# A change to a kernel

A Trainium2 kernel in Tile for eight cores. Each change is traced through the code before it is run; then its result is given, and at the end why.

## The inputs

From the reference program:

~~~python
kernel_name = 'mk_adj_preln_d1_adj_r2_39692c'
_drawn_inputs = setup_float32
def setup_float32(seed: int=0):
    np.random.seed(seed)
    _w = jnp.asarray
    def _rec_inputs():
        import jax
        import jax.numpy as jnp
        _gk = jax.random.key(0)
        x = -0.001547 + 1.001 * jax.random.normal(jax.random.fold_in(_gk, 1), (64, 128, 128), jnp.float32)
        _w = (1.0 + jnp.arange(128, dtype=jnp.float32)) ** (-0.5)
        _w = _w / _w.mean()
        _pij = jnp.clip(0.125 * _w[:, None] * _w[None, :], 0.0, 1.0)
        _a = jax.random.uniform(jax.random.fold_in(_gk, 2), (64, 128, 128)) < _pij
        _a = jnp.logical_or(_a, jnp.swapaxes(_a, -1, -2))
        _a = jnp.logical_or(_a, jnp.eye(128, dtype=bool))
        _af = _a.astype(jnp.float32)
        _af = _af * jax.random.uniform(jax.random.fold_in(_gk, 3), (64, 128, 128), jnp.float32, 0.05, 4.99997)
        adj = _af
        return (x, adj)
    x, adj = _rec_inputs()
    def _L0_gnn_setup():
        import jax, jax.numpy as jnp
        import numpy as np
        B, N, NAB, NF, NG = (8, 128, 128, 128, 64)
        CUTOFF = 5.0
        LN2 = float(np.log(2.0))
        def ssp(x):
            return jax.nn.softplus(x) - LN2
        key = jax.random.key(0)
        ks = jax.random.split(key, 12)
        r = jax.random.normal(ks[0], (B, N, NAB), dtype=jnp.float32)
        e = jax.random.uniform(ks[1], (B, N, N), dtype=jnp.float32) * CUTOFF
        A = (jax.random.uniform(ks[2], (B, N, N)) < 0.3).astype(jnp.float32)
        s = 0.05
        W1 = jax.random.normal(ks[3], (NF, NG), dtype=jnp.float32) * s
        b1 = jnp.zeros((NF,), jnp.float32)
        W2 = jax.random.normal(ks[4], (NF, NF), dtype=jnp.float32) * s
        b2 = jnp.zeros((NF,), jnp.float32)
        Wa = jax.random.normal(ks[5], (NF, NAB), dtype=jnp.float32) * s
        Wd1 = jax.random.normal(ks[6], (NAB, NF), dtype=jnp.float32) * s
        bd1 = jnp.zeros((NAB,), jnp.float32)
        Wd2 = jax.random.normal(ks[7], (NAB, NAB), dtype=jnp.float32) * s
        bd2 = jnp.zeros((NAB,), jnp.float32)
        return {'r': r, 'e': e, 'A': A, 'W1': W1, 'b1': b1, 'W2': W2, 'b2': b2, 'Wa': Wa, 'Wd1': Wd1, 'bd1': bd1, 'Wd2': Wd2, 'bd2': bd2}
    _L0_gnn_all = _L0_gnn_setup()
    _L0_gnn_in = {k: v for k, v in _L0_gnn_all.items() if k in ('W1', 'b1', 'W2', 'b2', 'Wa', 'Wd1', 'bd1', 'Wd2', 'bd2')}
    del _L0_gnn_all
    return {'x': x, 'adj': adj, 'L0_gnn_W1': _L0_gnn_in['W1'], 'L0_gnn_b1': _L0_gnn_in['b1'], 'L0_gnn_W2': _L0_gnn_in['W2'], 'L0_gnn_b2': _L0_gnn_in['b2'], 'L0_gnn_Wa': _L0_gnn_in['Wa'], 'L0_gnn_Wd1': _L0_gnn_in['Wd1'], 'L0_gnn_bd1': _L0_gnn_in['bd1'], 'L0_gnn_Wd2': _L0_gnn_in['Wd2'], 'L0_gnn_bd2': _L0_gnn_in['bd2']}
def setup_float32(seed=0):
    import zlib
    import numpy as np
    out = dict(_drawn_inputs(seed))
    spreads = {'L0_gnn_b1': (0.0, 0.1),
     'L0_gnn_b2': (0.0, 0.1),
     'L0_gnn_bd1': (0.0, 0.346),
     'L0_gnn_bd2': (0.0, 0.1)}
    factors = {}
    for name, (base, spread) in spreads.items():
        noise = np.random.default_rng([zlib.crc32(name.encode()), seed]).standard_normal(out[name].shape)
        drawn = base * np.exp(spread * noise) if base else spread * noise
        out[name] = jnp.asarray(drawn.astype(out[name].dtype))
    for name, factor in factors.items():
        out[name] = (out[name] * factor).astype(out[name].dtype)
    return out
def setup_inputs():
    return {k: jnp.asarray(v).astype(jnp.bfloat16) for k, v in setup_float32(0).items()}
~~~

## The kernel

This version passes the check below.

~~~python
import contextlib
import math
import numpy as np
import ml_dtypes
from concourse import mybir
import concourse.bass as bass
AF = mybir.ActivationFunctionType
OP = mybir.AluOpType
BF = mybir.dt.bfloat16
F32 = mybir.dt.float32
I32 = mybir.dt.int32
ET = mybir.EngineType
NB = 8
LN2 = math.log(2.0)
WIDTH = 5.0 / 63.0
GSCALE = math.sqrt(0.5) / WIDTH
MAGIC = 8388608.0
CH = 7
NG = 5
NS = NG * CH
NV = NG * 128
def input_shard_spec():
    return {
        "x": (("core_a", "core_b", "hbm"), None, None),
        "adj": (("core_a", "core_b", "hbm"), None, None),
    }
def kernel(tc, ins, outs):
    nc = tc.nc
    x, adj = ins["x"], ins["adj"]
    out = outs[0]
    bf = ml_dtypes.bfloat16
    ar = np.arange(128)
    cst_np = np.zeros((128, 128 * 9), np.float32)
    cst_np[:, 0:128] = np.eye(128)
    cst_np[:, 128:256] = (ar[:, None] <= ar[None]) - 256.0 * np.eye(128)
    cst_np[:, 256:384] = ar[:, None] < ar[None]
    cst_np[0, 384:512] = ar
    cst_np[0, 512:768] = -16.0
    cst_np[:, 768:896] = 1.0
    ln2_hi = float(np.float32(-LN2).astype(bf))
    cst_np[:, 896:1024] = ln2_hi
    cst_np[:, 1024:1152] = -LN2 - ln2_hi
    cst_d = nc.inline_tensor(cst_np.astype(bf), name="cst_bf")
    fc_np = np.zeros((128, 8), np.float32)
    fc_np[:, 0:NG] = 16.0 * (7 - 128.0 * np.arange(NG)[None])
    fc_np[:, NG] = -GSCALE * WIDTH * (ar % 64)
    fc_d = nc.inline_tensor(fc_np, name="cst_f32")
    sel_np = np.zeros((128, 2 * CH, 64), np.float32)
    for k in range(2 * CH):
        sel_np[(k // CH) * 8 + k % CH, k, :] = 1.0
    sel_d = nc.inline_tensor(sel_np.reshape(128, 2 * CH * 64).astype(bf), name="cst_sel")
    PARTS = ((0,), (1, 2), (3, 4))
    with (
        tc.sbuf_pool(name="const", bufs=1) as cp,
        tc.sbuf_pool(name="scat", bufs=36) as sp,
        tc.sbuf_pool(name="hbuf", bufs=3) as hp,
        tc.psum_pool(name="psA", bufs=2) as psA,
        tc.psum_pool(name="psZ", bufs=3) as psZ,
        tc.psum_pool(name="psY", bufs=1) as psY,
        tc.manual_schedule(engines={ET.PE, ET.Activation, ET.DVE, ET.Pool}),
        contextlib.ExitStack() as stack,
    ):
        early = stack.enter_context(contextlib.ExitStack())
        ep = early.enter_context(tc.sbuf_pool(name="early", bufs=1))
        wp = early.enter_context(tc.sbuf_pool(name="work", bufs=1))
        kp = early.enter_context(tc.sbuf_pool(name="keys", bufs=8))
        warm = cp.tile([128, 1], BF, name="warm")
        nc.vector.memset(warm[:], 0.0)
        adjN = cp.tile([128, NB, 128], BF, name="adjN")
        nc.sync.dma_start(out=adjN[:], in_=adj.rearrange("b i j -> i b j"))
        cst = cp.tile([128, 1152], BF, name="cst")
        nc.scalar.dma_start(out=cst[:], in_=cst_d[:, :])
        fc = cp.tile([128, 8], F32, name="fc")
        nc.scalar.dma_start(out=fc[:], in_=fc_d[:, :])
        nc.scalar.activation(warm[:], warm[:], AF.Derivative_Erf)
        xN = ep.tile([128, NB, 128], BF, name="xN")
        nc.sync.dma_start(out=xN[:], in_=x.rearrange("b i j -> i b j"))
        sel = ep.tile([128, 2 * CH * 64], BF, name="sel")
        nc.gpsimd.dma_start(out=sel[:], in_=sel_d[:, :])
        wraw = ep.tile([128, 5, 128], BF, name="wraw")
        nc.sync.dma_start(out=wraw[:, 0, 0:64], in_=ins["L0_gnn_W1"][:, :])
        nc.sync.dma_start(out=wraw[:, 0, 64:128], in_=ins["L0_gnn_W1"][:, :])
        for n, k in enumerate(("W2", "Wa", "Wd1", "Wd2")):
            nc.sync.dma_start(out=wraw[:, n + 1, :], in_=ins["L0_gnn_" + k][:, :])
        bcol = cp.tile([128, 2], BF, name="bcol")
        for n, k in enumerate(("b1", "bd1")):
            nc.sync.dma_start(out=bcol[:, n : n + 1], in_=ins["L0_gnn_" + k].rearrange("(p o) -> p o", o=1))
        brow = cp.tile([1, 2, 128], BF, name="brow")
        for n, k in enumerate(("b2", "bd2")):
            nc.sync.dma_start(out=brow[:, n, :], in_=ins["L0_gnn_" + k].rearrange("(o f) -> o f", o=1))
        xR = cp.tile([128, 2, 512], BF, name="xR")
        nc.sync.dma_start(
            out=xR[:].rearrange("p g (k e) -> p g k e", k=4),
            in_=x.rearrange("(g b) (i k) e -> (b i) g k e", g=2, k=4),
        )
        ident = cst[:, 0:128]
        Upm = cst[:, 128:256]
        Ust = cst[:, 256:384]
        rowl = cst[:, 384:512]
        rowr = cst[:, 512:768]
        ones = cst[:, 768:896]
        nln2 = (cst[:, 896:1024], cst[:, 1024:1152])
        goff = fc[:, 0:NG]
        offb = fc[:, NG : NG + 1]
        iot = ep.tile([128, NV], I32, name="iot")
        nc.gpsimd.iota(iot[:], pattern=[[1, NV]], base=0, channel_multiplier=0)
        iota = ep.tile([128, NV], F32, name="iota")
        nc.gpsimd.tensor_copy(iota[:], iot[:])
        X = [ep.tile([128, 4, 256], BF, name=f"X{gm}") for gm in range(2)]
        Pm = [cp.tile([128, NV], BF, name=f"Pm{b}") for b in range(NB)]
        aTs, dcs, sqs, chs = {}, {}, {}, {}
        def transp(gm):
            aT = aTs[gm] = psA.tile([128, 4, 128], BF, name="aT", tag="mm")
            for b4 in range(4):
                nc.tensor.transpose(aT[:, b4, :], adjN[:, 4 * gm + b4, :], ident)
        def counts(gm):
            dc = dcs[gm] = psA.tile([128, 4, 128], F32, name="dc", tag="mm")
            for b4 in range(4):
                nc.tensor.matmul(dc[:, b4, :], nz[:, 4 * gm + b4, :], Upm, start=True, stop=True)
        def chunks(gm):
            ch = chs[gm] = wp.tile([128, 4, 128], F32, name="ch")
            nc.scalar.activation(ch[:], dcs[gm][:], AF.Copy, bias=MAGIC + 52.0, scale=1.0 / CH)
        def order(gm):
            ch = chs[gm]
            nc.vector.tensor_scalar(ch[:], ch[:], MAGIC, 9.0, OP.subtract, OP.mult)
            nc.vector.tensor_tensor(X[gm][:, :, 128:256], ch[:], dcs[gm][:], OP.add)
        def square(b):
            sq = sqs[b] = wp.tile([128, NV], BF, name="sq", bufs=4)
            nc.scalar.activation(sq[:], iota[:], AF.Square, bias=nmid[:, b : b + 1], scale=2.0)
        def onehot(b):
            nc.vector.tensor_scalar(Pm[b][:], sqs[b][:], nsq[:, b : b + 1], None, OP.is_lt)
        mv = cp.tile([128, NB, 2], F32, name="mv")
        def stats(b):
            st = wp.tile([128, 6], F32, name="st", bufs=2)
            nc.vector.bn_stats(st[:], xN[:, b, :])
            nc.vector.bn_aggr(mv[:, b, :], st[:])
        nz = ep.tile([128, NB, 128], BF, name="nz")
        nc.vector.tensor_scalar(nz[:], adjN[:], 0.0, None, OP.not_equal)
        dg = psZ.tile([128, NB], F32, name="dg", tag="z")
        for b in range(NB):
            nc.tensor.matmul(dg[:, b : b + 1], nz[:, b, :], ones[:, 0:1], start=True, stop=True)
        nch = cp.tile([128, NB], F32, name="nch")
        nchb = cp.tile([128, NB], BF, name="nchb")
        nc.vector.tensor_scalar(nch[:], dg[:], float(CH // 2), 1.0 / CH, OP.add, OP.mult)
        nc.vector.tensor_scalar(nch[:], nch[:], MAGIC, None, OP.add)
        nc.vector.tensor_scalar(nchb[:], nch[:], MAGIC, None, OP.subtract)
        counts(0)
        transp(0)
        chunks(0)
        nc.scalar.copy(X[0][:, :, 0:128], aTs[0][:])
        bps = psZ.tile([128, 2, NB], F32, name="bps", tag="z")
        nc.tensor.matmul(bps[:, 0, :], Ust, nchb[:], start=True, stop=True)
        nc.tensor.matmul(bps[:, 1, :], ones, nchb[:], start=True, stop=True)
        nm1 = cp.tile([128, NB], F32, name="nm1")
        nc.vector.tensor_scalar(nm1[:], nchb[:], -1.0, None, OP.add)
        nsq = cp.tile([128, NB], F32, name="nsq")
        nc.vector.tensor_tensor(nsq[:], nchb[:], nchb[:], OP.mult)
        nmid = cp.tile([128, NB], F32, name="nmid")
        nc.vector.scalar_tensor_tensor(nmid[:], bps[:, 0, :], -2.0, nm1[:], OP.mult, OP.subtract)
        ovf = cp.tile([128, NB], F32, name="ovf")
        novf = cp.tile([128, 1], F32, name="novf")
        keep = cp.tile([128, 1], F32, name="keep")
        novi = cp.tile([128, 1], I32, name="novi")
        b16 = cp.tile([128, NB], F32, name="b16")
        nc.vector.tensor_scalar(b16[:], bps[:, 0, :], 16.0, None, OP.mult)
        rel = cp.tile([128, NB, NG], BF, name="rel")
        nc.vector.tensor_tensor(
            rel[:], b16[:].unsqueeze(2).to_broadcast([128, NB, NG]),
            goff.unsqueeze(1).to_broadcast([128, NB, NG]), OP.add,
        )
        for b in range(4):
            square(b)
        order(0)
        nc.vector.tensor_scalar(ovf[:], bps[:, 1, :], NV + 0.5, None, OP.is_gt, OP.add, accum_out=novf[:])
        nc.vector.tensor_scalar(keep[:], novf[:], 0.5, None, OP.is_lt)
        nc.vector.tensor_copy(novi[:], novf[:])
        for b in range(4):
            onehot(b)
            stats(b)
        kc = [[ep.tile([128, 4, len(p), 8], F32, name=f"kc{gm}_{n}") for n, p in enumerate(PARTS)] for gm in range(2)]
        Dm = [[cp.tile([128, 4, 128], BF, name=f"Dm{gm}_{g}") for g in range(NG)] for gm in range(2)]
        A2P = [[cp.tile([128, 4, 128], BF, name=f"A2P{gm}_{g}") for g in range(NG)] for gm in range(2)]
        eT = [[ep.tile([128, 4, 128], BF, name=f"eT{gm}_{n}") for n in range(len(PARTS))] for gm in range(2)]
        part_of = {g: (n, p.index(g)) for n, p in enumerate(PARTS) for g in p}
        keys = {}
        ACT_SQ = (10, 12, 14, 16, 18)
        def gatherA(k):
            gm, g, bp = k // 10, k % 10 // 2, k % 2
            pg = psZ.tile([128, 2, 2, 128], F32, name="pg", tag="z")
            pm = [Pm[4 * gm + 2 * bp + bb][:, 128 * g : 128 * g + 128] for bb in range(2)]
            for bb in range(2):
                nc.tensor.matmul(
                    pg[:, :, bb, :], pm[bb], X[gm][:, 2 * bp + bb, :].rearrange("p (k i) -> p k i", k=2),
                    start=bb == 0, stop=False,
                )
            for bb in range(2):
                b = 4 * gm + 2 * bp + bb
                nc.tensor.matmul(
                    pg[:, 1, bb, :], pm[bb], rel[:, b, g : g + 1].to_broadcast([128, 128]), start=False, stop=False
                )
            nc.tensor.matmul(pg[:, 1], rowl, rowr, start=False, stop=True)
            key = keys[k] = kp.tile([128, 2, 128], F32, name="key")
            kv = key[:].rearrange("p b i -> p (b i)").bitcast(BF).rearrange("p (b i t) -> p b i t", b=2, t=2)
            nc.vector.tensor_scalar(key[:].bitcast(I32), pg[:, 1].bitcast(I32), -2147483648, None, OP.bitwise_or)
            nc.scalar.copy(kv[:, :, :, 0], pg[:, 0])
            if k in ACT_SQ:
                nc.scalar.activation(A2P[gm][g][:, 2 * bp : 2 * bp + 2, :], pg[:, 0], AF.Square)
        def gatherB(k):
            gm, g, bp = k // 10, k % 10 // 2, k % 2
            n, gi = part_of[g]
            key = keys.pop(k)
            kv = key[:].rearrange("p b i -> p (b i)").bitcast(BF).rearrange("p (b i t) -> p b i t", b=2, t=2)
            for bb in range(2):
                nc.vector.max(kc[gm][n][:, 2 * bp + bb, gi, :], key[:, bb, :])
            bs = slice(2 * bp, 2 * bp + 2)
            nc.gpsimd.tensor_copy(Dm[gm][g][:, bs, :], kv[:, :, :, 1])
            if k not in ACT_SQ:
                nc.gpsimd.tensor_tensor(A2P[gm][g][:, bs, :], kv[:, :, :, 0], kv[:, :, :, 0], OP.mult)
        def etrans(gm, n):
            m = 8 * len(PARTS[n])
            pt = psZ.tile([m, 4, 128], BF, name="pt", tag="z")
            for b4 in range(4):
                ev = kc[gm][n][:, b4].rearrange("p g s -> p (g s)").bitcast(BF)
                nc.tensor.transpose(pt[:, b4, :], ev.rearrange("p (s t) -> p s t", t=2)[:, :, 0], ident)
            nc.scalar.copy(eT[gm][n][0:m], pt[:])
        def part_units(gm):
            u = []
            for n, p in enumerate(PARTS):
                u += [((gm, n, s), (gm, n, s + 1)) for s in range(0, len(p) * CH - 1, 2)]
            return u
        units = part_units(0) + [((0, 0, CH - 1), (1, 0, CH - 1))] + part_units(1)
        NU = len(units)
        G = {}
        def slot_of(t):
            gm, n, s = t
            return gm, PARTS[n][s // CH], s % CH
        def gauss(u0):
            n = min(2, NU - u0)
            pa = psA.tile([128, 2, 512], F32, name="pa", tag="mm")
            gt = cp.tile([128, 2, 512], BF, name=f"g{u0}")
            for d in range(n):
                (ga, na, sa), (gb, nb, sb) = units[u0 + d]
                G[u0 + d] = gt[:, d, :]
                if ga == gb:
                    nc.tensor.matmul(
                        pa[:, d, :], sel[:, 64 * sa : 64 * sa + 128], eT[ga][na][:].rearrange("p b v -> p (b v)"),
                        start=True, stop=True,
                    )
                else:
                    for h, (gg, nn, ss) in enumerate(units[u0 + d]):
                        nc.tensor.matmul(
                            pa[64 * h : 64 * h + 64, d, :], sel[:, 64 * ss : 64 * ss + 64],
                            eT[gg][nn][:].rearrange("p b v -> p (b v)"), start=True, stop=True,
                            tile_position=(0, 64 * h),
                        )
            nc.scalar.activation(gt[:, 0:n, :], pa[:, 0:n, :], AF.Derivative_Erf, bias=offb, scale=GSCALE)
        S = {}
        def scatter(t, eng, pool):
            gm, g, s = slot_of(t)
            st = S[t] = pool.tile([128, 4, 128], BF, name="S")
            nc.vector.tensor_scalar(st[:], Dm[gm][g][:], -1.0 - s, None, OP.is_equal)
            eng.tensor_tensor(st[:], st[:], A2P[gm][g][:], OP.mult)
        bc = cp.tile([128, 2], F32, name="bc")
        wT = cp.tile([128, 5, 128], BF, name="wT")
        W1T, W2T, WaT, Wd1T, Wd2T = (wT[:, n, :] for n in range(5))
        brep = cp.tile([128, 2, 128], F32, name="brep")
        xb = cp.tile([128, 2, 4, 128], F32, name="xb")
        rf = [cp.tile([128, 4, 128], BF, name=f"rf{gm}") for gm in range(2)]
        rfb = [cp.tile([128, 4, 128], BF, name=f"rfb{gm}") for gm in range(2)]
        A2T = [cp.tile([128, 4, 128], BF, name=f"A2T{gm}") for gm in range(2)]
        rfP = [[cp.tile([128, 4, 128], BF, name=f"rfP{gm}_{g}") for g in range(NG)] for gm in range(2)]
        sd = cp.tile([128, NB], F32, name="sd")
        vv = cp.tile([128, NB], F32, name="vv")
        r0s, psx = {}, {}
        def weights():
            wps = psZ.tile([128, 5, 128], BF, name="wps", tag="z")
            for n in range(5):
                nc.tensor.transpose(wps[:, n, :], wraw[:, n, :], ident)
            nc.scalar.activation(wT[:, 0, :], wps[:, 0, :], AF.Copy, scale=math.sqrt(math.pi) / 2.0)
            nc.scalar.copy(wT[:, 1:5, :], wps[:, 1:5, :])
        def biases():
            bpp = psZ.tile([128, 2, 128], F32, name="bpp", tag="z")
            for n, wt in enumerate((W2T, Wd2T)):
                nc.tensor.matmul(bpp[:, n, :], nln2[0], wt, start=True, stop=False)
                nc.tensor.matmul(bpp[:, n, :], nln2[1], wt, start=False, stop=False)
                nc.tensor.matmul(bpp[:, n, :], ones[0:1, :], brow[0:1, n, :], start=False, stop=True)
            nc.scalar.copy(brep[:], bpp[:])
        def rsqrt():
            nc.vector.tensor_scalar(vv[:], mv[:, :, 1], 1e-5, None, OP.add)
            nc.vector.tensor_scalar(sd[:].bitcast(I32), vv[:].bitcast(I32), 1, None, OP.logical_shift_right)
            nc.vector.tensor_scalar(sd[:].bitcast(I32), sd[:].bitcast(I32), -1.0, float(0x5F3759DF), OP.mult, OP.add)
            for _ in range(3):
                nt = wp.tile([128, NB], F32, name="nt")
                nc.gpsimd.tensor_tensor(nt[:], sd[:], sd[:], OP.mult)
                nc.gpsimd.tensor_tensor(nt[:], nt[:], vv[:], OP.mult)
                nc.gpsimd.tensor_scalar(nt[:], nt[:], -0.5, 1.5, OP.mult, OP.add)
                nc.gpsimd.tensor_tensor(sd[:], sd[:], nt[:], OP.mult)
        def normalise(gm):
            bs = slice(4 * gm, 4 * gm + 4)
            xc = wp.tile([128, 4, 128], F32, name="xc")
            nc.gpsimd.tensor_tensor(xc[:], xN[:, bs, :], mv[:, bs, 0:1].to_broadcast([128, 4, 128]), OP.subtract)
            r0 = r0s[gm] = wp.tile([128, 4, 128], BF, name="r0", bufs=2)
            nc.gpsimd.tensor_tensor(r0[:], xc[:], sd[:, bs].unsqueeze(2).to_broadcast([128, 4, 128]), OP.mult)
        def features(gm):
            pt = psZ.tile([128, 4, 128], BF, name="ptx", tag="z")
            for b4 in range(4):
                nc.tensor.transpose(pt[:, b4, :], r0s[gm][:, b4, :], ident)
            rT = psx[gm] = wp.tile([128, 4, 128], BF, name="rT", bufs=2)
            nc.scalar.activation(rT[:], pt[:], AF.Relu)
        def features2(gm):
            prf = psZ.tile([128, 4, 128], F32, name="prf", tag="z")
            for b4 in range(4):
                nc.tensor.matmul(prf[:, b4, :], psx[gm][:, b4, :], WaT, start=True, stop=True)
            nc.scalar.copy(rf[gm][:], prf[:])
        def extras(gm):
            nc.gpsimd.tensor_tensor(
                rfb[gm][:], rf[gm][:], brep[:, 0, :].unsqueeze(1).to_broadcast([128, 4, 128]), OP.mult
            )
            nc.gpsimd.tensor_tensor(A2T[gm][:], X[gm][:, :, 0:128], X[gm][:, :, 0:128], OP.mult)
        def residual(gm):
            nc.gpsimd.tensor_tensor(
                xb[:, gm], xR[:, gm].rearrange("p (k e) -> p k e", k=4),
                brep[:, 1, :].unsqueeze(1).to_broadcast([128, 4, 128]), OP.add,
            )
        def gather_rf(gm, g):
            pf = psZ.tile([128, 4, 128], F32, name="pf", tag="z")
            for b4 in range(4):
                nc.tensor.matmul(
                    pf[:, b4, :], Pm[4 * gm + b4][:, 128 * g : 128 * g + 128], rf[gm][:, b4, :], start=True, stop=True
                )
            nc.scalar.copy(rfP[gm][g][:], pf[:])
        for gm in range(2):
            for n in range(len(PARTS)):
                nc.gpsimd.memset(eT[gm][n][:], 0.0)
        nc.gpsimd.tensor_copy(bc[:], bcol[:])
        todo = {}
        def at(step, fn, *args):
            todo.setdefault(step, []).append((fn, args))
        for k in range(20):
            at(k, gatherA, k)
            at(k + 1, gatherB, k)
        for gm in range(2):
            at(10 * gm + 2, etrans, gm, 0)
            at(10 * gm + 6, etrans, gm, 1)
            at(10 * gm + 10, etrans, gm, 2)
        at(1, transp, 1)
        at(1, nc.scalar.copy, X[1][:, :, 0:128], aTs.get(1))
        for k in range(4):
            at(k, stats, 4 + k)
        at(4, rsqrt)
        at(6, normalise, 0)
        at(8, normalise, 1)
        at(2, counts, 1)
        at(3, chunks, 1)
        at(4, order, 1)
        for b in range(4):
            at(2 + b, square, 4 + b)
            at(4 + b, onehot, 4 + b)
        at(4, weights)
        at(6, biases)
        at(9, features, 0)
        at(10, features, 1)
        at(11, features2, 0)
        at(12, features2, 1)
        for s, u in zip((3, 7, 8, 9, 10, 11, 12, 13, 14, 15, 17, 18, 19, 20, 21, 22, 23, 24), range(0, NU, 2)):
            at(s, gauss, u)
        at(14, extras, 0)
        at(20, extras, 1)
        for g in range(NG):
            at(14 + 2 * g, gather_rf, 0, g)
        first = [t for u in units[:18] for t in u if t[0] == 0]
        for n, t in enumerate(first):
            at(8 + n * 16 // len(first), scatter, t, nc.gpsimd if n % 3 == 1 else nc.vector, sp)
        at(24, scatter, units[17][1], nc.gpsimd, sp)
        for step in range(25):
            for fn, args in todo.get(step, []):
                if fn == nc.scalar.copy:
                    fn(args[0], aTs[1][:])
                else:
                    fn(*args)
        yden = cp.tile([128, 2, 512], BF, name="yden")
        def dense(gm):
            yd = psY.tile([128, 4, 128], F32, name="yd", tag="y")
            for pp in range(64):
                pa = psA.tile([128, 512], F32, name="pd", tag="mm")
                for h in range(2):
                    nc.tensor.matmul(
                        pa[64 * h : 64 * h + 64, :], ident[:, 2 * pp + h : 2 * pp + h + 1].to_broadcast([128, 64]),
                        adjN[:, 4 * gm : 4 * gm + 4, :], start=True, stop=True, tile_position=(0, 64 * h),
                    )
                gd = hp.tile([128, 512], BF, name="gd", bufs=1)
                nc.scalar.activation(gd[:], pa[:], AF.Derivative_Erf, bias=offb, scale=GSCALE)
                ph = psA.tile([128, 2, 512], F32, name="phd", tag="mm")
                for h in range(2):
                    sl = slice(64 * h, 64 * h + 64)
                    nc.tensor.matmul(ph[:, h, :], W1T[sl, :], gd[sl, :], start=True, stop=True)
                hd = hp.tile([128, 2, 512], BF, name="hs", bufs=4)
                nc.scalar.activation(hd[:], ph[:], AF.Softplus, bias=bc[:, 0:1])
                for h in range(2):
                    z = psZ.tile([128, 4, 128], F32, name="zd", tag="z")
                    for b4 in range(4):
                        nc.tensor.matmul(z[:, b4, :], hd[:, h, 128 * b4 : 128 * b4 + 128], W2T, start=True, stop=True)
                    o = hp.tile([128, 4, 128], BF, name="o", bufs=8)
                    nc.vector.tensor_tensor(o[:], z[:], rf[gm][:], OP.mult)
                    for b4 in range(4):
                        i = 2 * pp + h
                        nc.tensor.matmul(
                            yd[:, b4, i : i + 1], o[:, b4, :], A2T[gm][:, b4, i : i + 1], start=True, stop=True
                        )
            q = psZ.tile([128, 4, 128], F32, name="qd", tag="z")
            for b4 in range(4):
                nc.tensor.matmul(q[:, b4, :], rfb[gm][:, b4, :], A2T[gm][:, b4, :], start=True, stop=True)
            qs = hp.tile([128, 512], F32, name="hs", bufs=4)
            nc.vector.tensor_copy(qs[:], q[:].rearrange("p b i -> p (b i)"))
            nc.vector.tensor_tensor(yden[:, gm, :], yd[:].rearrange("p b i -> p (b i)"), qs[:], OP.add)
        nc.gpsimd.memset(yden[:], 0.0)
        flag = nc.values_load(novi[0:1, 0:1], min_val=0, max_val=NB)
        with tc.If(flag > 0):
            for gm in range(2):
                dense(gm)
        early.close()
        lp = stack.enter_context(tc.sbuf_pool(name="late", bufs=1, reuse_waits="tile"))
        sp2 = stack.enter_context(tc.sbuf_pool(name="scat2", bufs=24, reuse_waits="tile"))
        every = [lp.tile([128, 8, 512], BF, name=f"every{gm}") for gm in range(2)]
        yps = {}
        cnt = {}
        fin = {}
        def ybegin(gm):
            y = yps[gm] = psY.tile([128, 4, 128], F32, name="yps", tag="y")
            for b4 in range(4):
                nc.tensor.matmul(y[:, b4, :], rfb[gm][:, b4, :], A2T[gm][:, b4, :], start=b4 == 0, stop=False)
            cnt[gm] = 0
        def w1(us):
            phs = [psA.tile([128, 2, 512], F32, name="ph", tag="mm") for u in us]
            for u, ph in zip(us, phs):
                for h in range(2):
                    sl = slice(64 * h, 64 * h + 64)
                    nc.tensor.matmul(ph[:, h, :], W1T[sl, :], G[u][sl, :], start=True, stop=True)
            for u, ph in zip(us, phs):
                hs[u] = hp.tile([128, 2, 512], BF, name="hs", bufs=4)
                nc.scalar.activation(hs[u][:], ph[:], AF.Softplus, bias=bc[:, 0:1])
        def w2(u, hs):
            res = []
            for h, t in enumerate(units[u]):
                gm, g, s = slot_of(t)
                z = psZ.tile([128, 4, 128], F32, name="z", tag="z")
                for b4 in range(4):
                    nc.tensor.matmul(z[:, b4, :], hs[:, h, 128 * b4 : 128 * b4 + 128], W2T, start=True, stop=True)
                o = hp.tile([128, 4, 128], BF, name="o", bufs=8)
                if h == 1 and u % 2 == 0:
                    zs = hp.tile([128, 4, 128], BF, name="zs", bufs=2)
                    nc.scalar.copy(zs[:], z[:])
                    nc.vector.tensor_tensor(o[:], zs[:], rfP[gm][g][:], OP.mult)
                else:
                    nc.vector.tensor_tensor(o[:], z[:], rfP[gm][g][:], OP.mult)
                res.append((t, o))
            return res
        def yacc(t, o):
            gm = t[0]
            if gm not in yps:
                ybegin(gm)
            cnt[gm] += 1
            for b4 in range(4):
                nc.tensor.matmul(
                    yps[gm][:, b4, :], o[:, b4, :], S[t][:, b4, :], start=False, stop=cnt[gm] == NS and b4 == 3
                )
        def finish(gm, stage):
            if stage == 0:
                fin["ysb"] = lp.tile([128, 4, 128], BF, name="ysb")
                nc.vector.scalar_tensor_tensor(
                    fin["ysb"][:], yps[gm][:], keep[:], yden[:, gm, :].rearrange("p (b i) -> p b i", b=4),
                    OP.mult, OP.add,
                )
            elif stage == 1:
                y1 = psZ.tile([128, 4, 128], F32, name="y1", tag="z")
                nc.tensor.matmul(y1[:], Wd1T, fin["ysb"][:], start=True, stop=True)
                fin["s"] = lp.tile([128, 4, 128], BF, name="s")
                nc.scalar.activation(fin["s"][:], y1[:], AF.Softplus, bias=bc[:, 1:2])
            elif stage == 2:
                y2 = psZ.tile([128, 4, 128], F32, name="y2", tag="z")
                sv = fin["s"][:].rearrange("p b (i k) -> p b i k", k=4)
                for k in range(4):
                    for b4 in range(4):
                        nc.tensor.matmul(
                            y2[32 * b4 : 32 * b4 + 32, k, :], sv[:, b4, :, k], Wd2T,
                            start=True, stop=True, tile_position=(0, 32 * b4),
                        )
                mine = lp.tile([128, 4, 128], BF, name=f"mine{gm}")
                nc.vector.tensor_tensor(mine[:], y2[:], xb[:, gm], OP.add)
                with tc.collective(replica_groups=[list(range(8))], shared_outs=[every[gm][:]], sems=1) as cc:
                    (recv,) = cc.sems
                    cc.remote_dma_broadcast_einops(
                        every[gm][:], mine[:].rearrange("p k e -> p (k e)"), remote_sem=recv, repeat="R p f -> S p R f"
                    )
                    cc.wait_inc(recv, 16, acquire=[every[gm][:]])
                nc.sync.dma_start(
                    out=out.rearrange("(r g b) (i k) e -> g (b i) r (k e)", r=8, g=2, k=4)[gm], in_=every[gm][:]
                )
        hs = {}
        w1([0, 1])
        pend = []
        late = []
        rest = [t for u in units[18:] for t in u]
        for u in range(NU + 2):
            now = w2(u, hs.pop(u)) if u < NU else []
            for t, o in pend:
                yacc(t, o)
            if u == 18:
                finish(0, 0)
            if u % 2 == 0 and u + 2 < NU:
                w1([v for v in (u + 2, u + 3) if v < NU])
            pend = [x for x in now if x[0][0] == 0]
            pend += late
            late = [x for x in now if x[0][0] == 1]
            if u == 19:
                finish(0, 1)
            elif u == 21:
                finish(0, 2)
            for j in range(17):
                if u == 4 + j * 14 // 10:
                    for t in rest[2 * j : 2 * j + 2]:
                        scatter(t, nc.gpsimd, sp2)
            if u % 3 == 0 and 3 <= u < 3 + 3 * NG:
                gather_rf(1, u // 3 - 1)
            if u in (6, 8):
                residual((u - 6) // 2)
        for stage in range(3):
            finish(1, stage)
~~~

## The check

Each version is built for the chip and then run in the instruction-level simulator with its race detector on. The run must end, and the outputs must be finite and agree with the reference within bounds. A version can fail by a data race, a semaphore race, a deadlock, NaN or inf, wrong values, a read of memory that it has not written, or a refusal by the build. The simulator fills memory that was never written with NaN and refuses most reads of bytes that still belong to an earlier tile. Tile gives a tile its slot at its first write; tiles of one tag take their slots in the order in which the code first writes them, while other ready work may be reordered; a deadlock over slots is found when the kernel is built.

## Change 1, to the kernel above

~~~diff
--- before.py
+++ after.py
@@ -258,8 +258,11 @@
         def scatter(t, eng, pool):
             gm, g, s = slot_of(t)
             st = S[t] = pool.tile([128, 4, 128], BF, name="S")
-            nc.vector.tensor_scalar(st[:], Dm[gm][g][:], -1.0 - s, None, OP.is_equal)
-            eng.tensor_tensor(st[:], st[:], A2P[gm][g][:], OP.mult)
+            if eng is nc.gpsimd:
+                eng.scalar_tensor_tensor(st[:], Dm[gm][g][:], -1.0 - s, A2P[gm][g][:], OP.is_equal, OP.mult)
+            else:
+                eng.tensor_scalar(st[:], Dm[gm][g][:], -1.0 - s, None, OP.is_equal)
+                eng.tensor_tensor(st[:], st[:], A2P[gm][g][:], OP.mult)
         bc = cp.tile([128, 2], F32, name="bc")
         wT = cp.tile([128, 5, 128], BF, name="wT")
         W1T, W2T, WaT, Wd1T, Wd2T = (wT[:, n, :] for n in range(5))
~~~

### Trace

1. The diff has one hunk, in `scatter`.
   - When `eng is nc.gpsimd`, two instructions (a DVE `tensor_scalar` is_equal and a Pool `tensor_tensor` mult) become one Pool `scalar_tensor_tensor`: `st = (Dm == -1.0 - s) * A2P`.
   - Otherwise both instructions go to `eng`, which is `nc.vector` at those calls.
   - It touches tag "S" in pools `sp` (36 slots) and `sp2` (24 slots), and reads `Dm` and `A2P`. No PSUM, shape or manual semaphore changes.

2. Which calls take each branch? `part_units` gives ranges of 3, 7 and 7 units per `gm`, so `units` holds 17 + 1 + 17 = 35. `first` holds 35 tiles, and those with `n % 3 == 1` (n = 1, 4, ..., 34) go to Pool, which is 12 tiles. `units[17][1]` goes to Pool, and so do all 34 tiles of `rest`. Pool therefore runs 47 of the new instructions. The other 23 tiles emit exactly the old pair on DVE.

3. Is the value the same? For s = 0 the scalar is -1.0, for s = 3 it is -4.0, and for s = 6 it is -7.0. The first operator gives 1.0 or 0.0, and the second multiplies by a bf16 `A2P` element, so the result is that element or zero. The old intermediate, 1 or 0 in bf16, was also exact. The argument order (in0, scalar, in1, op0, op1) agrees with the `nmid` line, `bps[:, 0, :], -2.0, nm1[:], OP.mult, OP.subtract`. The values agree.

4. Are the inputs written before they are read? `first` starts at step 8 with `gm` 0, g 0. `Dm[0][0]` is written by `gatherB` 0 and 1 at steps 1 and 2. At n = 17, `8 + n * 16 // len(first)` is 15, while the last `gm` 0 gather, `gatherB(9)`, is at step 10. The n = 34 tile is at step 23. `units[17][1]` is (1, 0, 6), at step 24, and it needs `gatherB(10)` and `gatherB(11)`, at steps 11 and 12. Does any early n outrun its g? g = 1 starts at n = 7, step 11, after `gatherB(3)` at step 4; g = 4 starts at n = 28, step 20. All are written first.

5. Does a Pool read after a Pool write matter? `Dm` comes from `nc.gpsimd.tensor_copy`. The Trainium skill's GPSIMD page warns that consecutive Pool instructions are no barrier between cores, but only where another core's partitions are read. Here every operand spans the same 128 partitions, so each core reads its own, and Tile generates the wait for Pool's own writes in any case. For `k in ACT_SQ`, `A2P` comes from ScalarE, and Tile generates that wait.

6. Could the first writer of "S" moving from DVE to Pool form a slot cycle? `sp` takes 35 + 1 = 36 tiles, so no slot is reused. `sp2` takes 34 tiles in 24 slots, so ten are reused. Pair j = 12 comes at u = 4 + 168 // 10 = 20 and reuses unit 18's slots. Unit 18 enters `late` at u = 18, `pend` at u = 19, and `yacc` runs at u = 20, before the scatter lines. Pair j = 13 (u = 22) needs unit 19, accumulated at 21; pair j = 16 (u = 26) needs unit 22, accumulated at 24. Every wait points back in program order, so the slots close.

7. Could Pool reach `sp2` memory while the early pools' readers still run? `early.close()` comes first, and `reuse_waits="tile"` covers the first write whichever engine makes it. The tile has one writer now instead of two, which removes a cross-engine edge.

8. Are the operands legal for Pool's memory? `st`, `Dm` and `A2P` are all SBUF bf16 `[128, 4, 128]` tiles, so the no-PSUM rule is kept.

9. Is the instruction itself legal on Pool? The kernel's Pool calls are `iota`, `memset`, `tensor_copy`, `tensor_tensor` and `tensor_scalar`. Both existing `scalar_tensor_tensor` calls, `nmid` and `ysb`, are on `nc.vector`, though both read PSUM, so their placement proves nothing. More telling is `rsqrt`, which on SBUF operands spells its Pool arithmetic as separate two-operand steps. The Trainium skill treats `scalar_tensor_tensor` under VectorE (the list of checked two-input instructions) and names no Pool form. For GPSIMD it describes `tensor_tensor`, `memset`, `tensor_copy` and `iota`. No line establishes that Pool accepts the fused form, and nothing in the code closes this question.

10. Weighing: values, ordering, slots and memory all close. The only exposure is the fused opcode on Pool, which would be met while the kernel is built, before any simulated value exists. With 47 such instructions it cannot be avoided by schedule. The forecast is a build refusal, held with moderate confidence since the printed lines do not settle it; otherwise the version would pass.

Verdict before the run: the build refuses it (chance of passing: 39 in 100).

### Result

The version was refused by the build.

~~~text
ValueError: I-527: Engine Pool is invalid for TensorScalarPtr instruction. Must be DVE. A scalar_tensor_tensor runs only on the Vector engine (DVE), and the compiler refuses the program. Use nc.vector.scalar_tensor_tensor
~~~

## Trying a fix

Step 9 left open whether Pool takes the fused form; I-527 answers: `TensorScalarPtr` on Pool is invalid, "Must be DVE". The fault is `eng.scalar_tensor_tensor`. A repair that keeps the fusion must issue it on `nc.vector`; splitting it on Pool would undo that.

~~~diff
--- before.py
+++ after.py
@@ -260,5 +260,5 @@
             st = S[t] = pool.tile([128, 4, 128], BF, name="S")
             if eng is nc.gpsimd:
-                eng.scalar_tensor_tensor(st[:], Dm[gm][g][:], -1.0 - s, A2P[gm][g][:], OP.is_equal, OP.mult)
+                nc.vector.scalar_tensor_tensor(st[:], Dm[gm][g][:], -1.0 - s, A2P[gm][g][:], OP.is_equal, OP.mult)
             else:
                 eng.tensor_scalar(st[:], Dm[gm][g][:], -1.0 - s, None, OP.is_equal)
~~~

All 47 fused instructions now go to DVE, where the `nmid` and `ysb` calls already build. The first write of each "S" tile is on DVE again, as in the passing kernel, so the slot waits point back as before. The new edge is that DVE waits for Pool's or ScalarE's `A2P`, always written earlier in program order. Both inputs start at partition 0. A second build rule on the bf16 operands is the small remaining risk. Chance of passing: 94 in 100.

The patched version passed the check.

The run confirms that the fused form builds on DVE and that its values and slots hold in the simulator; the patched version was not run on a chip. The patch cures the fault and keeps the fusion. It gives up Pool's share: 47 multiplies move to DVE. "The new edge" is new for those 47 tiles only, since the other 23 already multiplied on DVE.

## Why change 1 failed

The deciding rule comes from the build's message: a `scalar_tensor_tensor` runs only on the Vector engine. Operand shapes, memory, values and schedule play no part in the refusal. Before the change, `scatter` was protected because it made its mask with `nc.vector.tensor_scalar` and gave `eng` only a `tensor_tensor`, so no fused instruction could reach Pool.

On a chip. The build refuses this version, so no program exists and nothing reaches a chip.

The trace in hindsight. The forecast was right, and step 9 decided it. It rested partly on a guess, since it said that no line establishes whether Pool accepts the form; the message settles that doubt. The patched version passed, which bears out steps 3 and 6 on values and slots for the form on DVE.

Two steps hold false statements. In step 9, "The kernel's Pool calls are `iota`, `memset`, `tensor_copy`, `tensor_tensor` and `tensor_scalar`" leaves out `nc.gpsimd.dma_start`, which loads `sel`. That step also says that `rsqrt` writes its Pool arithmetic as "separate two-operand steps", but `nc.gpsimd.tensor_scalar(nt[:], nt[:], -0.5, 1.5, OP.mult, OP.add)` takes a tensor and two scalars and applies two operators in one instruction. In step 4, g = 1 starts at n = 6, step 10, not at "n = 7, step 11", because part 0 puts only six tiles at the front of `first`; g = 4 starts at n = 27, not n = 28, though its step 20 is right. The writes still come first, with `gatherB(3)` at step 4 and `gatherB(9)` at step 10. The refusal depends on none of these statements.

Recounted and correct: 35 units, 12 + 1 + 34 = 47 fused instructions, 23 pairs left on DVE, and pairs j = 12, 13 and 16 at u = 20, 22 and 26.

To carry over. When a change fuses two instructions into one on another engine, check that the engine accepts that very instruction; here `scalar_tensor_tensor` is for DVE only, although `tensor_scalar` and `tensor_tensor` each build on Pool.
